# A change to a kernel

A Trainium2 kernel in raw Bass. Each change is traced through the code before it is run; then its result is given, and at the end why.

## The inputs

From the reference program:

~~~python
kernel_name = 'mk_xattn_seq_d2_seqx_r8_27a5d9'
~~~

The reference program's inputs, by name, type and shape:

~~~text
x: float32 [32, 64, 512]
ctx_4096: float32 [32, 64, 512]
mask_Bx1x4096_ff1: float32 [32, 1, 512]
L0_xattn_Wq: float32 [512, 512]
L0_xattn_Aq: float32 [512, 16]
L0_xattn_Bq: float32 [16, 512]
L0_xattn_Wk: float32 [512, 128]
L0_xattn_Ak: float32 [512, 16]
L0_xattn_Bk: float32 [16, 128]
L0_xattn_Wv: float32 [512, 128]
L0_xattn_Av: float32 [512, 16]
L0_xattn_Bv: float32 [16, 128]
L0_xattn_Wo: float32 [512, 512]
L0_xattn_Ao: float32 [512, 16]
L0_xattn_Bo: float32 [16, 512]
L1_xattn_W_in: float32 [192, 64]
L1_xattn_b_in: float32 [192]
L1_xattn_W_out: float32 [64, 64]
L1_xattn_b_out: float32 [64]
~~~

## The kernel

This version passes the check below. Parts that the changes do not touch are left out, as marked.

~~~python
from contextlib import ExitStack
import concourse.bass as bass
from concourse import mybir
F32 = mybir.dt.float32
F32R = mybir.dt.float32r
BF16 = mybir.dt.bfloat16
ACT = mybir.ActivationFunctionType
ALU = mybir.AluOpType
AX_X = mybir.AxisListType.X
N, S, H = 32, 64, 512
PAIRS = N // 2
P = 128
KT = H // P
NKV, REP, HD = 8, 4, 16
R = 16
CH, NC, NH1, HD1 = 64, 8, 8, 8
QD = 32
SCALE0 = HD ** -0.5
SCALE1 = HD1 ** -0.5
LORA = 2.0
EPS = 1e-5
PARTS = 3
MROWS = 32 * PARTS
UNITS1, UNITS0 = NC, 4
UNITS = UNITS1 + UNITS0
RING = 4
LOWS = 16
LOW = LOWS * P + 2 * P + 2 * H
CONSTS = 24 + QD + S
SROWS = 3 * QD
def low_factors(t, n):
    a = t[:, n * P:(n + 1) * P]
    right = LOWS * P
    if n < 2 * KT:
        return a, t[:, right + (n % 2) * P:right + (n % 2 + 1) * P], P
    right += 2 * P + (0 if n < 3 * KT else H)
    return a, t[:, right:right + H], H
def build(nc, xT, xn, cT, cn, mask, wq, wkv, wo, low, w1, consts, folds, fold1, ones1, b1v, w1bias, out):
    with ExitStack() as ctx:
        def sb(name, shape, dt=F32):
            return ctx.enter_context(nc.sbuf_tensor(name, shape, dt))
        def ps(name, dt=F32):
            return ctx.enter_context(nc.psum_tensor(name, [P, H], dt))
        def sem(name):
            return ctx.enter_context(nc.semaphore(name))
        masked_dram = nc.dram_tensor("masked_rows", (PAIRS, 2 * NC, 2, 2 * CH), BF16, kind="Internal").ap()
        k0_dram = nc.dram_tensor("k0_parts", (2, P, 2 * S), F32, kind="Internal").ap()
        q0_dram = nc.dram_tensor("q0_parts", (2, P, REP * 2 * S), F32, kind="Internal").ap()
        wq_sb = sb("wq_sb", [P, KT, REP, P])
        wkv_sb = sb("wkv_sb", [P, KT, 2, P])
        wo_sb = sb("wo_sb", [P, REP, H])
        woh = sb("woh", [P, REP, H], F32R)
        wol = sb("wol", [P, REP, H], F32R)
        low_sb = sb("low_sb", [P, LOW])
        w1_sb = sb("w1_sb", [P, 3, P])
        consts_sb = sb("consts_sb", [P, CONSTS])
        b1v_sb = sb("b1v_sb", [S, 1])
        w1bias_sb = sb("w1bias_sb", [S, P])
        b1_sb = consts_sb[:, 0:4]
# ... lines 60 to 66 left out
        folds_sb = sb("folds_sb", [P, 18, P], BF16)
# ... lines 68 to 72 left out
        masked_sb = sb("masked_sb", [N, 2, NC, 2, CH], BF16)
# ... lines 74 to 94 left out
        o0 = sb("o0", [P, REP, 2, S])
# ... lines 96 to 125 left out
        SN = [ps("sn0"), ps("sn1")]
        ST = [ps("st0"), ps("st1")]
        PR = [ps("pr0"), ps("pr1")]
        PV = [ps("pv0"), ps("pv1")]
        ld_first = sem("ld_first")
        ld_wkv = sem("ld_wkv")
        ld_wq = sem("ld_wq")
        ld_wo = sem("ld_wo")
        ld_mask = sem("ld_mask")
        ld_fold = sem("ld_fold")
        ld_v1b = sem("ld_v1b")
        ld_bias = sem("ld_bias")
        ld_x = sem("ld_x")
        ld_c = sem("ld_c")
# ... lines 140 to 145 left out
        ld_qk1 = sem("ld_qk1")
        st_km = sem("st_km")
        st_k0 = sem("st_k0")
        st_q0 = sem("st_q0")
        st_out = sem("st_out")
        set_mask = sem("set_mask")
        set_w = sem("set_w")
        set_bias = sem("set_bias")
        set_wo = sem("set_wo")
        set_pool = sem("set_pool")
        set_low = sem("set_low")
        pe_kv0 = sem("pe_kv0")
        pe_q0 = sem("pe_q0")
        pe_sn = sem("pe_sn")
        pe_qk1 = sem("pe_qk1")
        pe_v1 = sem("pe_v1")
        pe_mt = sem("pe_mt")
        pe_st = sem("pe_st")
        pe_pv = sem("pe_pv")
        pe_o1 = sem("pe_o1")
        pe_o0 = sem("pe_o0")
        ac_q0h = sem("ac_q0h")
        ac_k0h = sem("ac_k0h")
# ... lines 169 to 180 left out
        dv_p0 = sem("dv_p0")
        dv_qk1l = sem("dv_qk1l")
        dv_s1 = sem("dv_s1")
        dv_r1 = sem("dv_r1")
        dv_n1 = sem("dv_n1")
        dv_r0 = sem("dv_r0")
        dv_n0 = sem("dv_n0")
# ... lines 188 to 197 left out
        fold1, folds = (a.bitcast(BF16) for a in (fold1, folds))
        BANK_MM = dict(start=True, stop=True)
        block = ctx.enter_context(nc.Block())
        def after(eng, signal, count):
            if not isinstance(count, int) or count > 0:
                eng.wait_ge(signal, count)
        @block.sync
        def _(sp):
            def load_x(j):
                sp.dma_start(xT_sb[:], xT[bass.ds(j * P, P)]).then_inc(ld_x, 16)
            def load_c(j):
                sp.dma_start(cT_sb[:], cT[bass.ds(j * P, P)]).then_inc(ld_c, 16)
            def load_cn(j):
                sp.dma_start(cn_sb[:], cn[bass.ds(j * P, P), :]).then_inc(ld_cn, 16)
            def load_rows(j):
                sp.dma_start(xn_sb[:], xn[bass.ds(j * P, P), :]).then_inc(ld_xn, 16)
                for n in range(2):
                    sp.dma_start(mk_sb[n * S:(n + 1) * S, :],
                                 mask[bass.ds(j * 2 + n, 1), :].to_broadcast([S, H])).then_inc(ld_mk, 16)
            def part_out(dram, m, part, ready, j, stored):
                sp.wait_ge(ready, j + 1)
                sp.dma_start(dram[m], part).then_inc(stored, 16)
            def stack(dst, dram, order, stored, j, done):
                sp.wait_ge(stored, j * 32 + 32)
                for k, m in enumerate(order):
                    sp.dma_start(dst[k * QD:(k + 1) * QD],
                                 dram[m].rearrange("(a p) n -> p a n", a=4)).then_inc(done, 16)
            def spread_qk1(j):
                after(sp, po_m1, j * 8)
                for m, (own, other, dst) in enumerate(((q1h, q1l, qs1), (k1l, k1h, ks1))):
                    sp.wait_ge(ac_qk1h, j * 2 + m + 1)
                    sp.wait_ge(dv_qk1l, j * 2 + m + 1)
                    for n in range(2):
                        rows, moved = slice(n * S, (n + 1) * S), slice((1 - n) * S, (2 - n) * S)
                        sp.dma_start(dst[rows, n, :], own[rows, :].bitcast(F32)).then_inc(ld_qk1, 16)
                        sp.dma_start(dst[moved, n, :], other[rows, :].bitcast(F32)).then_inc(ld_qk1, 16)
            def load_masked(j):
                sp.dma_start(fold1_sb[MROWS:MROWS + PARTS].rearrange("p a c n h t -> p (a c n h t)"),
                             masked_dram[bass.ds(j, 1)].rearrange("o a n k -> o (a n k)")
                             .to_broadcast([PARTS, 4 * NC * 2 * CH])).then_inc(ld_km, 16)
            for n in range(2):
                sp.dma_start(mask_sb[n * PAIRS:(n + 1) * PAIRS],
                             mask.rearrange("(j n) h -> n j h", n=2)[n]).then_inc(ld_mask, 16)
            load_cn(0)
            sp.dma_start(w1_sb[:], w1).then_inc(ld_first, 16)
            sp.dma_start(consts_sb[:], consts).then_inc(ld_first, 16)
            for hp in range(2):
                for g in range(2):
                    sp.dma_start(fold1_sb[:, hp, g * 4:(g + 1) * 4].rearrange("p c n h t -> p (c n h t)"),
                                 fold1[:, hp]).then_inc(ld_fold, 16)
            for g in range(2):
                sp.dma_start(mT1[:, g, :], folds[:, 16, :]).then_inc(ld_fold, 16)
            sp.dma_start(w1bias_sb[:], w1bias).then_inc(ld_bias, 16)
            sp.dma_start(b1v_sb[:], b1v).then_inc(ld_bias, 16)
            sp.wait_ge(set_mask, 2)
            for n in range(2):
                sp.dma_start(masked_dram[:, :, n, :], masked_sb[n * PAIRS:(n + 1) * PAIRS]
                             .rearrange("p a c h t -> p (a c) (h t)")).then_inc(st_km, 16)
            load_c(0)
            sp.wait_ge(st_km, 16 * 2)
            sp.wait_ge(ld_fold, 16 * 7)
            load_masked(0)
            load_x(0)
            spread_qk1(0)
            sp.wait_ge(pe_v1, 1)
            load_cn(1)
            load_rows(0)
            def step(i, more, more_cn):
                if more:
                    sp.wait_ge(pe_kv0, i + 1)
                    load_c(i + 1)
                after(sp, ld_k0, i * 48)
                part_out(k0_dram, 0, k0h[:].bitcast(F32).rearrange("p b t -> p (b t)"), ac_k0h, i, st_k0)
                part_out(k0_dram, 1, k0l[:].bitcast(F32).rearrange("p b t -> p (b t)"), dv_k0l, i, st_k0)
                after(sp, po_kb0, i * 2)
                stack(ks0[:].rearrange("p a b t -> p a (b t)"), k0_dram, (0, 0, 1), st_k0, i, ld_k0)
                after(sp, ld_q0, i * 48)
                part_out(q0_dram, 0, q0h[:].bitcast(F32).rearrange("p b r q -> p (b r q)"), ac_q0h, i, st_q0)
                part_out(q0_dram, 1, q0l[:].bitcast(F32).rearrange("p b r q -> p (b r q)"), dv_q0l, i, st_q0)
                if more:
                    sp.wait_ge(pe_q0, i + 1)
                    load_x(i + 1)
                stack(qs0[:].bitcast(F32).rearrange("p a b m -> p a (b m)"), q0_dram, (0, 1, 0), st_q0, i, ld_q0)
                if more:
                    spread_qk1(i + 1)
                after(sp, dv_out, i)
                if not isinstance(i, int) or i > 0:
                    sp.dma_start(out[bass.ds((i - 1) * P, P), :], res[:]).then_inc(st_out, 16)
                    load_rows(i)
                if more:
                    sp.wait_ge(pe_st, i * UNITS + UNITS1)
                    load_masked(i + 1)
                if more_cn:
                    sp.wait_ge(pe_v1, i + 2)
                    load_cn(i + 2)
# ... lines 293 to 301 left out
        def _(pe):
            mm = nc.tensor.matmul
            def project_q1(j):
                pe.wait_ge(ld_cn, j * 16 + 16)
                mm(PR[0][:], w1_sb[:, 0], cn_sb[:], **BANK_MM).then_inc(pe_qk1, 1)
            def project_k1():
                mm(PR[1][:], w1_sb[:, 1], cn_sb[:], **BANK_MM).then_inc(pe_qk1, 1)
            def project_v1(j, a, b):
                if a == 0:
                    after(pe, ac_ex, j * UNITS - 1)
                for c in range(a, b):
                    for dup in range(2):
                        last = mm(ST[0][dup * CH:(dup + 1) * CH, c * S:(c + 1) * S],
                                  cn_sb[:, c * CH:(c + 1) * CH], w1_sb[:, 2, dup * S:(dup + 1) * S], **BANK_MM)
                if b == NC:
                    last.then_inc(pe_v1, 1)
            pe.wait_ge(ld_first, 16 * 2)
            project_q1(0)
            project_k1()
            project_v1(0, 0, NC)
            banks = SN
            pe.wait_ge(set_low, 16)
            for n in range(LOWS):
                a, b, w = low_factors(low_sb, n)
                if n >= 2:
                    pe.wait_ge(set_w, n - 1)
                mm(banks[n % 2][:, 0:w], a, b, **BANK_MM).then_inc(set_bias, 1)
            pe.wait_ge(ld_bias, 16 * 2)
            mm(PV[0][:, 0:1], w1bias_sb[:], b1v_sb[:], **BANK_MM).then_inc(set_bias, 1)
            pe.wait_ge(set_w, LOWS + 1)
            pe.wait_ge(ld_fold, 16 * 7)
            def step(i, first, more):
                def maxima1(c):
                    if c < 2:
                        after(pe, ac_w0, i * 2)
                    else:
                        pe.wait_ge(dv_mx, i * UNITS + c - 1)
                    for hp in range(2):
                        o = SN[c % 2][:, hp * 256:(hp + 1) * 256]
                        mm(o, qm1h[:, c, 2 * hp:2 * hp + 2, :].rearrange("p h q -> p (h q)"),
                           kb1h[:, c].rearrange("p a t -> p (a t)"), start=True, stop=False)
                        last = mm(o, negc_sb, fold1_sb[:, 0, c].rearrange("p n h t -> p (n h t)"),
                                  start=False, stop=True)
                    last.then_inc(pe_sn, 1)
                def maxima0(u):
                    b, rp = u // 2, u % 2
                    pe.wait_ge(dv_mx, i * UNITS + UNITS1 + u - 1)
                    mm(SN[u % 2][:], q0h[:, b, 2 * rp:2 * rp + 2, :].rearrange("p r q -> p (r q)"),
                       kb0h[:, b].rearrange("p g t -> p (g t)"), **BANK_MM).then_inc(pe_sn, 1)
                def project_q0(r):
                    for k in range(KT):
                        last = mm(PV[1][:, r * P:(r + 1) * P], wq_sb[:, k, r, :], xT_sb[:, k, :],
                                  start=(k == 0), stop=(k == KT - 1))
                    if r == REP - 1:
                        last.then_inc(pe_q0, 1)
                pe.wait_ge(ld_c, i * 16 + 16)
                after(pe, dv_n1, i * 2 - 1)
                for k in range(KT):
                    mm(PV[0][:, 0:P], wkv_sb[:, k, 0, :], cT_sb[:, k, :], start=(k == 0), stop=(k == KT - 1))
                pe.wait_ge(ac_m1, i * 16 + 8)
                pe.wait_ge(ld_km, i * 16 + 16)
                maxima1(0)
                for b in range(2):
                    for k in range(KT):
                        for dup in range(2):
                            last = mm(PV[0][dup * S:(dup + 1) * S, P + b * S:P + (b + 1) * S],
                                      cT_sb[:, k, b * S:(b + 1) * S], wkv_sb[:, k, 1, dup * S:(dup + 1) * S],
                                      start=(k == 0), stop=(k == KT - 1))
                last.then_inc(pe_kv0, 1)
                maxima1(1)
                if not first:
                    outputs1(i - 1)
                maxima1(2)
                pe.wait_ge(ld_x, i * 16 + 16)
                after(pe, dv_n1, i * 2)
                project_q0(0)
                maxima1(3)
                project_q0(1)
                pe.wait_ge(ac_m1, i * 16 + 16)
                maxima1(4)
                project_q0(2)
                maxima1(5)
                project_q0(3)
                maxima1(6)
                if more:
                    after(pe, dv_y, i)
                    project_q1(i + 1)
                maxima1(7)
                if not first:
                    outputs0(i - 1, 0)
                pe.wait_ge(po_kb0, i * 2 + 1)
                pe.wait_ge(ac_q0h, i + 1)
                maxima0(0)
                maxima0(1)
                pe.wait_ge(dv_p1, i * 5 + 5)
                mt = ST[1][:].bitcast(BF16)
                for g in range(2):
                    nc.tensor.transpose(mt[0:MROWS, g * P:(g + 1) * P], m1p[:, g].rearrange("p a m -> p (a m)"),
                                        ident_sb).then_inc(pe_mt, 1)
                if not first:
                    outputs0(i - 1, 1)
                def scores1(c):
                    if c == 0:
# ... lines 405 to 409 left out
                    for n in range(2):
                        o = ST[c % 2][:, n * 256:(n + 1) * 256]
                        kh = kb1h[:, c, 2 * n:2 * n + 2, :].rearrange("p h t -> p (h t)")
                        kx = kx1[:, c, 2 * n:2 * n + 2, :].rearrange("p h t -> p (h t)")
                        mm(o, kh, qm1h[:, c].rearrange("p h q -> p (h q)"), start=True, stop=False)
                        mm(o, kx, qx1[:, c, n].rearrange("p h q -> p (h q)"), start=False, stop=False)
                        for hp in range(2):
                            last = mm(o[:, hp * P:(hp + 1) * P],
                                      fold1_sb[:, hp, c, n].rearrange("p h t -> p (h t)"),
                                      mT1[:, c // 4, :], start=False, stop=(hp == 1))
                    last.then_inc(pe_st, 1)
                def values1(c):
                    if c == 0:
# ... lines 423 to 426 left out
                    for n in range(2):
                        for h in range(4):
                            last = mm(PV[c // 4][h * QD:(h + 1) * QD,
                                                 (n * 4 + c % 4) * CH:(n * 4 + c % 4 + 1) * CH],
                                      v1b[:, c, n, h, :],
                                      pT[:, c % RING, (n * 4 + h) * CH:(n * 4 + h + 1) * CH], **BANK_MM)
                    last.then_inc(pe_pv, 1)
                for c in range(NC):
                    scores1(c)
# ... lines 436 to 446 left out
                def scores0(u):
# ... lines 448 to 453 left out
                    for j in range(2):
# ... lines 455 to 458 left out
                        for rp in range(2):
                            last = mm(o[:, rp * P:(rp + 1) * P], fold0_sb[:, b, rp, pair, :], mT0[:],
                                      start=False, stop=(rp == 1))
                    last.then_inc(pe_st, 1)
                def values0(u):
                    pe.wait_ge(ac_ex, i * UNITS + UNITS1 + u + 1)
                    b = u // 2
                    for j in range(2):
                        pair = 2 * (u % 2) + j
                        rows = slice(pair * QD, (pair + 1) * QD)
                        pt = pT[:, u % RING, j * 256:(j + 1) * 256]
                        mm(SN[0][rows, b * 256:(b + 1) * 256], v0b[:, b, pair, :], pt, **BANK_MM)
                        last = mm(SN[1][rows, b * 256:(b + 1) * 256], ones0_sb, pt, **BANK_MM)
                    last.then_inc(pe_pv, 1)
                scores0(0)
                values1(NC - 1)
# ... lines 475 to 482 left out
            def outputs1(j):
                pe.wait_ge(dv_n1, j * 2 + 2)
                if not isinstance(j, int) or j < PAIRS - 1:
                    pe.wait_ge(ac_qk1h, j * 2 + 4)
                    pe.wait_ge(dv_qk1l, j * 2 + 4)
                for n in range(2):
                    last = mm(PR[0][n * S:(n + 1) * S, :], w1o_sb, o1n[:, n].rearrange("p g q -> p (g q)"),
                              **BANK_MM)
                last.then_inc(pe_o1, 1)
            def outputs0(j, half):
                if half == 0:
                    pe.wait_ge(ac_o0h, j + 1)
                    pe.wait_ge(po_o0l, j + 1)
                for r in (2 * half, 2 * half + 1):
                    oh = o0h[:, r].rearrange("p b q -> p (b q)")
                    ol = o0l[:, r].rearrange("p b q -> p (b q)")
                    mm(PR[1][:], oh, woh[:, r, :], start=(r == 0), stop=False)
                    mm(PR[1][:], oh, wol[:, r, :], start=False, stop=False)
                    last = mm(PR[1][:], ol, woh[:, r, :], start=False, stop=(r == REP - 1))
                if half == 1:
                    last.then_inc(pe_o0, 1)
            step(0, True, True)
            pe.wait_ge(set_wo, 2)
            with pe.Fori(1, PAIRS - 1) as i:
                step(i, False, True)
            step(PAIRS - 1, False, False)
            outputs1(PAIRS - 1)
            outputs0(PAIRS - 1, 0)
            outputs0(PAIRS - 1, 1)
        @block.scalar
        def _(act):
            f = nc.scalar.activation
            act.wait_ge(set_pool, 1)
            act.dma_start(low_sb[0:R, :], low).then_inc(set_low, 16)
            act.dma_start(wkv_sb[:], wkv).then_inc(ld_wkv, 16)
            act.dma_start(wq_sb[:], wq).then_inc(ld_wq, 16)
            act.dma_start(v1b[:], ones1).then_inc(ld_v1b, 16)
            act.dma_start(folds_sb[:], folds).then_inc(ld_fold, 16)
            act.dma_start(wo_sb[:], wo).then_inc(ld_wo, 16)
            def high_q1(j):
                after(act, ac_m1, j * 16)
                after(act, ld_qk1, j * 128)
                act.wait_ge(pe_qk1, j * 2 + 1)
                f(q1h[:], PR[0][:], ACT.Identity, bias=b1_sb[:, 0:1]).then_inc(ac_qk1h, 1)
            def high_k1(j):
                act.wait_ge(pe_qk1, j * 2 + 2)
                f(k1h[:], PR[1][:], ACT.Identity, bias=b1_sb[:, 1:2]).then_inc(ac_qk1h, 1)
            def mask_high1(j, group, a, b):
                chunks = slice(group * 4, group * 4 + 4)
                for m in range(a, b):
                    src, dst, sel = ((q1h, qm1h, selq_sb), (k1h, kb1h, selk_sb))[m // 4]
                    act.wait_ge(ac_qk1h, j * 2 + 2)
                    f(dst[:, chunks, m % 4, :],
                      src[:].bitcast(F32).rearrange("p (c q) -> p c q", c=NC)[:, chunks], ACT.Copy,
                      scale=sel[:, m % 4:m % 4 + 1]).then_inc(ac_m1, 1)
            def copy_v1(j):
                act.wait_ge(pe_v1, j + 1)
                for dup in range(2):
                    rows = slice(dup * CH, (dup + 1) * CH)
                    f(v1b[rows, :, :, :, dup * HD1:(dup + 1) * HD1].rearrange("p c n h d -> p c (n h) d"),
                      ST[0][rows].rearrange("p (c m d) -> p c m d", c=NC, d=HD1), ACT.Copy).then_inc(ac_v1, 1)
            def high_o0(j):
                act.wait_ge(dv_n0, j + 1)
                f(o0h[:].rearrange("p r b q -> p (r b q)"), o0[:].rearrange("p r b q -> p (r b q)"),
                  ACT.Copy).then_inc(ac_o0h, 1)
            act.wait_ge(ld_first, 16 * 2)
            high_q1(0)
            high_k1(0)
            mask_high1(0, 0, 0, 8)
            mask_high1(0, 1, 0, 8)
            act.wait_ge(ld_v1b, 16)
            copy_v1(0)
            def step(i, first, more):
                act.wait_ge(pe_kv0, i + 1)
                after(act, ld_k0, i * 48)
                f(k0h[:].rearrange("p b t -> p (b t)"), PV[0][:, 0:P], ACT.Copy).then_inc(ac_k0h, 1)
                if first:
                    act.wait_ge(set_pool, 2)
                for dup in range(2):
                    rows = slice(dup * S, (dup + 1) * S)
                    f(v0b[rows, :, :, dup * HD:(dup + 1) * HD],
                      PV[0][rows, P:2 * P].rearrange("p (b m d) -> p b m d", b=2, m=4),
                      ACT.Copy).then_inc(ac_v0, 1)
                if not first:
                    high_o0(i - 1)
                act.wait_ge(pe_q0, i + 1)
                after(act, ld_q0, i * 48)
                f(q0h[:].rearrange("p b r q -> p r b q"),
                  PV[1][:].rearrange("p (r b q) -> p r b q", r=REP, b=2), ACT.Copy).then_inc(ac_q0h, 1)
                if more:
                    high_q1(i + 1)
                mt = ST[1][:].bitcast(BF16)
                act.wait_ge(pe_mt, i * 3 + 2)
                for g in range(2):
                    f(mT1[0:MROWS, g, :], mt[0:MROWS, g * P:(g + 1) * P], ACT.Copy).then_inc(ac_mt, 1)
                def exps(u):
                    act.wait_ge(pe_st, i * UNITS + u + 1)
                    if u < RING:
                        after(act, pe_pv, i * UNITS)
                    else:
                        act.wait_ge(pe_pv, i * UNITS + u - RING + 1)
                    f(pT[:, u % RING, :], ST[u % 2][:], ACT.Exp,
                      scale=SCALE1 if u < UNITS1 else SCALE0).then_inc(ac_ex, 1)
                for u in range(UNITS1):
                    exps(u)
                    if more and u == 0:
                        high_k1(i + 1)
                    if more and u >= 4:
                        mask_high1(i + 1, 0, 2 * (u - 4), 2 * (u - 4) + 2)
                    if u == 4:
                        act.wait_ge(pe_mt, i * 3 + 3)
                        f(mT0[:], SN[0][:].bitcast(BF16)[0:MROWS, 0:P], ACT.Copy).then_inc(ac_mt, 1)
                for u in range(UNITS0):
                    exps(UNITS1 + u)
                    if more and u < UNITS0 - 1:
                        mask_high1(i + 1, 1, u, u + 1)
                act.wait_ge(pe_pv, i * UNITS + UNITS)
                after(act, dv_n0, i)
                f(sum0[:], SN[1][:], ACT.Copy).then_inc(ac_w0, 1)
                f(w0[:], SN[0][:], ACT.Copy).then_inc(ac_w0, 1)
                if more:
                    copy_v1(i + 1)
                if more:
                    mask_high1(i + 1, 1, 3, 8)
            step(0, True, True)
            with act.Fori(1, PAIRS - 1) as i:
                step(i, False, True)
            step(PAIRS - 1, False, False)
            high_o0(PAIRS - 1)
        @block.gpsimd
        def _(pool):
            g = nc.gpsimd
            g.memset(low_sb[:], 0.0).then_inc(set_pool, 1)
            g.memset(v0b[:], 0.0).then_inc(set_pool, 1)
            g.memset(minus_half[:], -0.5).then_inc(set_pool, 1)
            def set_out(dst, src, sel, blocks, width, done):
                shape = [src.shape[0], blocks, sel.shape[1], width]
                g.tensor_tensor(dst, src.unsqueeze(2).to_broadcast(shape),
                                sel.unsqueeze(1).unsqueeze(3).to_broadcast(shape), ALU.mult).then_inc(done, 1)
            def set_low1(j, group):
                chunks = slice(group * 4, group * 4 + 4)
                pool.wait_ge(ld_qk1, j * 128 + 128)
                for n in range(2):
                    set_out(qx1[:, chunks, n], qs1[:, n].rearrange("p (c q) -> p c q", c=NC)[:, chunks], selq_sb,
                            4, CH, po_m1)
                for n in range(2):
                    set_out(kx1[:, chunks, 2 * n:2 * n + 2],
                            ks1[:, n].rearrange("p (c t) -> p c t", c=NC)[:, chunks], selh_sb, 4, CH, po_m1)
            pool.wait_ge(ld_first, 16 * 2)
            set_low1(0, 0)
            set_low1(0, 1)
            pool.wait_ge(set_pool, 3)
            def low_o0(j):
                pool.wait_ge(ac_o0h, j + 1)
                g.tensor_tensor(o0l[:], o0[:], o0h[:].bitcast(F32), ALU.subtract).then_inc(po_o0l, 1)
            def residual(j):
                pool.wait_ge(ld_xn, j * 16 + 16)
                pool.wait_ge(dv_y, j + 1)
                g.tensor_tensor(y[:], y1[:], xn_sb[:], ALU.add).then_inc(po_y, 1)
            def deviation(j):
                pool.wait_ge(dv_st, j * 2 + 2)
                g.tensor_tensor(rstd[:], vare[:], minus_half[:], ALU.pow).then_inc(po_rstd, 1)
            def step(i, first, more):
                pool.wait_ge(ac_k0h, i + 1)
                set_out(kb0h[:], k0h[:].bitcast(F32), sel0_sb, 2, S, po_kb0)
                if not first:
                    low_o0(i - 1)
                    residual(i - 1)
                pool.wait_ge(ld_k0, i * 48 + 48)
                set_out(kx0[:].rearrange("p a b g t -> p (a b) g t"), ks0[:].rearrange("p a b t -> p (a b) t"),
                        selg_sb, 8, S, po_kb0)
                if not first:
                    deviation(i - 1)
                if more:
                    for group in range(2):
                        pool.wait_ge(pe_st, i * UNITS + 4 * group + 4)
                        set_low1(i + 1, group)
            step(0, True, True)
            with pool.Fori(1, PAIRS - 1) as i:
                step(i, False, True)
            step(PAIRS - 1, False, False)
            low_o0(PAIRS - 1)
            residual(PAIRS - 1)
            deviation(PAIRS - 1)
        @block.vector
        def _(dve):
            v = nc.vector
            dve.wait_ge(ld_mask, 16 * 2)
            for hp in range(2):
                v.tensor_scalar(masked_sb[:, hp], mask_sb[:].rearrange("p (c t) -> p c t", c=NC).unsqueeze(2)
                                .to_broadcast([N, NC, 2, CH]), 0.0, None, ALU.is_le).then_inc(set_mask, 1)
            def low_qk1(j):
                after(dve, ld_qk1, j * 128)
                for m, (hi, lo) in enumerate(((q1h, q1l), (k1h, k1l))):
                    dve.wait_ge(ac_qk1h, j * 2 + m + 1)
                    v.scalar_tensor_tensor(out=lo[:], in0=PR[m][:], scalar=b1_sb[:, m:m + 1],
                                           in1=hi[:].bitcast(F32), op0=ALU.add,
                                           op1=ALU.subtract).then_inc(dv_qk1l, 1)
            dve.wait_ge(ld_first, 16 * 2)
            low_qk1(0)
            whole = [wkv_sb[:, k, s, :] for k in range(KT) for s in range(2)]
            whole += [wq_sb[:, k].rearrange("p r m -> p (r m)") for k in range(KT)]
            whole += [wo_sb[:, r, :] for r in range(REP)]
            for n, w in enumerate(whole):
                dve.wait_ge(*((ld_wkv, 16) if n < 2 * KT else (ld_wq, 16) if n < 3 * KT else (ld_wo, 16)))
                dve.wait_ge(set_bias, n + 1)
                cols = P if n < 2 * KT else H
                v.scalar_tensor_tensor(out=w, in0=SN[n % 2][:, 0:cols], scalar=LORA, in1=w, op0=ALU.mult,
                                       op1=ALU.add).then_inc(set_w, 1)
            dve.wait_ge(set_bias, LOWS + 1)
            v.tensor_tensor(b1_sb[:, 3:4], PV[0][:, 0:1], b1_sb[:, 2:3], ALU.add).then_inc(set_w, 1)
            flat = "p r n -> p (r n)"
            dve.wait_ge(set_w, LOWS + 1)
            v.tensor_copy(woh[:].rearrange(flat), wo_sb[:].rearrange(flat)).then_inc(set_wo, 1)
            dve.wait_ge(set_wo, 1)
            v.tensor_tensor(wol[:].rearrange(flat), wo_sb[:].rearrange(flat), woh[:].bitcast(F32).rearrange(flat),
                            ALU.subtract).then_inc(set_wo, 1)
            def alone():
                dve.wait_ge(ld_mask, 16)
            def split3(m, p, r, done, at):
                v.tensor_copy(p[0], m).then_inc(done, 1)
                dve.wait_ge(done, at + 1)
                v.tensor_tensor(r[0], m, p[0], ALU.subtract).then_inc(done, 1)
                dve.wait_ge(done, at + 2)
                v.tensor_copy(p[1], r[0]).then_inc(done, 1)
                dve.wait_ge(done, at + 3)
                v.tensor_tensor(r[1], r[0], p[1], ALU.subtract).then_inc(done, 1)
                dve.wait_ge(done, at + 4)
                v.tensor_copy(p[2], r[1]).then_inc(done, 1)
            def reciprocal0(j, a, b):
                dve.wait_ge(ac_w0, j * 2 + 1)
                for k in range(a, b):
                    v.reciprocal(rec0[:, k * P:(k + 1) * P], sum0[:, k * P:(k + 1) * P]).then_inc(dv_r0, 1)
            def normalise0(j):
                dve.wait_ge(ac_w0, j * 2 + 2)
                dve.wait_ge(dv_r0, j * 4 + 4)
                v.tensor_tensor(o0[:].rearrange("p r b q -> p b r q"),
                                w0[:].rearrange("p (b r q) -> p b r q", b=2, r=REP),
                                rec0[:].rearrange("p (b r q) -> p b r q", b=2, r=REP),
                                ALU.mult).then_inc(dv_n0, 1)
            def masked_y(j):
                dve.wait_ge(pe_o1, j + 1)
                dve.wait_ge(ld_mk, j * 32 + 32)
                v.scalar_tensor_tensor(out=y1[:], in0=PR[0][:], scalar=b1_sb[:, 3:4], in1=mk_sb[:], op0=ALU.add,
                                       op1=ALU.mult).then_inc(dv_y, 1)
            def sum_z(j):
                dve.wait_ge(po_y, j + 1)
                dve.wait_ge(pe_o0, j + 1)
                v.tensor_tensor(z[:], PR[1][:], y[:], ALU.add).then_inc(dv_z, 1)
            def statistics(j):
                dve.wait_ge(dv_z, j + 1)
                v.bn_stats(stats[:], z[:]).then_inc(dv_bn, 1)
                alone()
                dve.wait_ge(dv_bn, j + 1)
                v.bn_aggr(mv[:], stats[:]).then_inc(dv_st, 1)
                dve.wait_ge(dv_st, j * 2 + 1)
                v.tensor_scalar(vare[:], mv[:, 1:2], EPS, None, ALU.add).then_inc(dv_st, 1)
            def normalise(j):
                dve.wait_ge(po_rstd, j + 1)
                after(dve, st_out, j * 16)
                v.tensor_scalar(res[:], z[:], mv[:, 0:1], rstd[:, 0:1], ALU.subtract,
                                ALU.mult).then_inc(dv_out, 1)
            def step(i, first, more):
                for u in range(UNITS1):
                    if u < 4 and not first:
                        reciprocal0(i - 1, u, u + 1)
                    dve.wait_ge(pe_sn, i * UNITS + u + 1)
                    v.tensor_reduce(m1[:, u // 4, (u % 4) * 8:(u % 4) * 8 + 8],
                                    SN[u % 2][:].rearrange("p (m t) -> p m t", t=CH), AX_X,
                                    ALU.max).then_inc(dv_mx, 1)
                    if u == 3 and not first:
                        normalise0(i - 1)
                    if u == 4 and not first:
                        masked_y(i - 1)
                    if u == 3:
                        dve.wait_ge(ac_v0, i * 2 + 2)
                        after(dve, ld_k0, i * 48)
                        v.tensor_tensor(k0l[:].rearrange("p b t -> p (b t)"), PV[0][:, 0:P],
                                        k0h[:].bitcast(F32).rearrange("p b t -> p (b t)"),
                                        ALU.subtract).then_inc(dv_k0l, 1)
                dve.wait_ge(dv_mx, i * UNITS + UNITS1)
                split3(m1[:], [m1p[:, :, k, :] for k in range(PARTS)], [m1r[:, k] for k in range(2)], dv_p1,
                       i * 5)
                for u in range(UNITS0):
                    dve.wait_ge(pe_sn, i * UNITS + UNITS1 + u + 1)
                    v.tensor_reduce(m0[:, u * NKV:(u + 1) * NKV],
                                    SN[u % 2][:].rearrange("p (m t) -> p m t", t=S), AX_X,
                                    ALU.max).then_inc(dv_mx, 1)
                    if u == 1 and not first:
                        sum_z(i - 1)
                    if u == 1:
                        dve.wait_ge(ac_q0h, i + 1)
                        after(dve, ld_q0, i * 48)
                        v.tensor_tensor(q0l[:].rearrange("p b r q -> p r b q"),
                                        PV[1][:].rearrange("p (r b q) -> p r b q", r=REP, b=2),
                                        q0h[:].bitcast(F32).rearrange("p b r q -> p r b q"),
                                        ALU.subtract).then_inc(dv_q0l, 1)
                    if u == 2 and more:
                        low_qk1(i + 1)
                dve.wait_ge(dv_mx, i * UNITS + UNITS)
                split3(m0[:], [m0p[:, k, :] for k in range(PARTS)], [m0r[:, k] for k in range(2)], dv_p0,
                       i * 5)
                if not first:
                    statistics(i - 1)
                if not first:
                    normalise(i - 1)
                for k in range(2):
                    alone()
                    dve.wait_ge(pe_pv, i * UNITS + 4 * k + 4)
                    v.stream_shuffle(sum1[:], PV[k][:], [j % 16 + 16 for j in range(32)]).then_inc(dv_s1, 1)
                    dve.wait_ge(dv_s1, i * 2 + k + 1)
                    v.reciprocal(rec1[:], sum1[:]).then_inc(dv_r1, 1)
                    dve.wait_ge(dv_r1, i * 2 + k + 1)
                    v.tensor_tensor(o1n[:, :, k, :], PV[k][:].rearrange("p (n q) -> p n q", n=2),
                                    rec1[:].rearrange("p (n q) -> p n q", n=2), ALU.mult).then_inc(dv_n1, 1)
            step(0, True, True)
            with dve.Fori(1, PAIRS - 1) as i:
# ... lines 800 to 807 left out
def lay_out(inp):
    import numpy as np
    def bf16(a):
        return (np.asarray(a, np.float32).view(np.uint32) >> 16).astype(np.uint16)
    x, c = np.asarray(inp["x"]), np.asarray(inp["ctx_4096"])
    def turned(a):
        return np.ascontiguousarray(a.reshape(PAIRS, P, KT, P).transpose(0, 3, 2, 1)).reshape(PAIRS * P, KT, P)
    def by_r(a, axis):
        s = a.shape
        a = a.reshape(s[:axis] + (NKV, REP, HD) + s[axis + 1:])
        return np.swapaxes(a, axis, axis + 1).reshape(s)
    def by_half(a):
        return a.reshape(-1, 4, 2, HD).transpose(0, 2, 1, 3).reshape(-1, P)
# ... lines 821 to 832 left out
    C = 64
    w1 = []
# ... lines 835 to 848 left out
    biases = [np.tile(b, 2).reshape(P, 1) for b in (bin_[0:C], bin_[C:2 * C], bout, np.zeros(C, np.float32))]
# ... lines 850 to 862 left out
    folds = np.zeros((P, 18, P), np.float32)
# ... lines 864 to 886 left out
def kernel(**inputs):
    import concourse.bacc as _bacc
    from concourse.bass_utils import run_bass_kernel_spmd as _run
    nc = _bacc.Bacc("TRN2", target_bir_lowering=False, num_devices=1)
    arrays = lay_out(inputs)
    args = {k: nc.dram_tensor(f"in_{k}", a.shape, mybir.dt.from_np(a.dtype), kind="ExternalInput").ap()
            for k, a in arrays.items()}
    out = nc.dram_tensor("out", (N * S, H), F32, kind="ExternalOutput").ap()
    build(nc, out=out, **args)
    r = _run(nc, [{f"in_{k}": a for k, a in arrays.items()}], core_ids=[0])
    return r.results[0]["out"].reshape(N, S, H)
~~~

## The check

Each version is built for the chip and then run in the instruction-level simulator with its race detector on. The run must end, and the outputs must be finite and agree with the reference within bounds. A version can fail by a data race, a semaphore race, a deadlock, NaN or inf, wrong values, a read of memory that it has not written, or a refusal by the build. The simulator fills memory that was never written with NaN and refuses most reads of bytes that still belong to an earlier tile.

## Change 1, to the kernel above

~~~diff
--- before.py
+++ after.py
@@ -153,6 +153,7 @@
         set_bias = sem("set_bias")
         set_wo = sem("set_wo")
         set_pool = sem("set_pool")
+        set_clear = sem("set_clear")
         set_low = sem("set_low")
         pe_kv0 = sem("pe_kv0")
         pe_q0 = sem("pe_q0")
@@ -235,30 +236,30 @@
                 sp.dma_start(fold1_sb[MROWS:MROWS + PARTS].rearrange("p a c n h t -> p (a c n h t)"),
                              masked_dram[bass.ds(j, 1)].rearrange("o a n k -> o (a n k)")
                              .to_broadcast([PARTS, 4 * NC * 2 * CH])).then_inc(ld_km, 16)
+            load_cn(0)
+            sp.dma_start(w1_sb[:], w1).then_inc(ld_first, 16)
+            sp.dma_start(consts_sb[:], consts).then_inc(ld_first, 16)
             for n in range(2):
                 sp.dma_start(mask_sb[n * PAIRS:(n + 1) * PAIRS],
                              mask.rearrange("(j n) h -> n j h", n=2)[n]).then_inc(ld_mask, 16)
-            load_cn(0)
-            sp.dma_start(w1_sb[:], w1).then_inc(ld_first, 16)
-            sp.dma_start(consts_sb[:], consts).then_inc(ld_first, 16)
+            sp.dma_start(w1bias_sb[:], w1bias).then_inc(ld_bias, 16)
+            sp.dma_start(b1v_sb[:], b1v).then_inc(ld_bias, 16)
+            load_c(0)
+            sp.wait_ge(set_mask, 2)
+            for n in range(2):
+                sp.dma_start(masked_dram[:, :, n, :], masked_sb[n * PAIRS:(n + 1) * PAIRS]
+                             .rearrange("p a c h t -> p (a c) (h t)")).then_inc(st_km, 16)
+            spread_qk1(0)
             for hp in range(2):
                 for g in range(2):
                     sp.dma_start(fold1_sb[:, hp, g * 4:(g + 1) * 4].rearrange("p c n h t -> p (c n h t)"),
                                  fold1[:, hp]).then_inc(ld_fold, 16)
             for g in range(2):
                 sp.dma_start(mT1[:, g, :], folds[:, 16, :]).then_inc(ld_fold, 16)
-            sp.dma_start(w1bias_sb[:], w1bias).then_inc(ld_bias, 16)
-            sp.dma_start(b1v_sb[:], b1v).then_inc(ld_bias, 16)
-            sp.wait_ge(set_mask, 2)
-            for n in range(2):
-                sp.dma_start(masked_dram[:, :, n, :], masked_sb[n * PAIRS:(n + 1) * PAIRS]
-                             .rearrange("p a c h t -> p (a c) (h t)")).then_inc(st_km, 16)
-            load_c(0)
             sp.wait_ge(st_km, 16 * 2)
             sp.wait_ge(ld_fold, 16 * 7)
             load_masked(0)
             load_x(0)
-            spread_qk1(0)
             sp.wait_ge(pe_v1, 1)
             load_cn(1)
             load_rows(0)
@@ -319,16 +320,18 @@
             project_q1(0)
             project_k1()
             project_v1(0, 0, NC)
-            banks = SN
+            def low_product(n, bank):
+                a, b, w = low_factors(low_sb, n)
+                mm(bank[:, 0:w], a, b, **BANK_MM).then_inc(set_bias, 1)
             pe.wait_ge(set_low, 16)
-            for n in range(LOWS):
-                a, b, w = low_factors(low_sb, n)
+            for n in range(3 * KT):
                 if n >= 2:
                     pe.wait_ge(set_w, n - 1)
-                mm(banks[n % 2][:, 0:w], a, b, **BANK_MM).then_inc(set_bias, 1)
+                low_product(n, SN[n % 2])
+            pe.wait_ge(set_w, 3 * KT - 1)
             pe.wait_ge(ld_bias, 16 * 2)
-            mm(PV[0][:, 0:1], w1bias_sb[:], b1v_sb[:], **BANK_MM).then_inc(set_bias, 1)
-            pe.wait_ge(set_w, LOWS + 1)
+            mm(SN[0][:, 0:1], w1bias_sb[:], b1v_sb[:], **BANK_MM).then_inc(set_bias, 1)
+            pe.wait_ge(set_w, 2 * KT)
             pe.wait_ge(ld_fold, 16 * 7)
             def step(i, first, more):
                 def maxima1(c):
@@ -358,6 +361,8 @@
                 after(pe, dv_n1, i * 2 - 1)
                 for k in range(KT):
                     mm(PV[0][:, 0:P], wkv_sb[:, k, 0, :], cT_sb[:, k, :], start=(k == 0), stop=(k == KT - 1))
+                if first:
+                    pe.wait_ge(set_w, 3 * KT + 1)
                 pe.wait_ge(ac_m1, i * 16 + 8)
                 pe.wait_ge(ld_km, i * 16 + 16)
                 maxima1(0)
@@ -371,6 +376,10 @@
                 maxima1(1)
                 if not first:
                     outputs1(i - 1)
+                else:
+                    pe.wait_ge(dv_qk1l, 2)
+                    for n in range(2):
+                        low_product(3 * KT + n, PR[n])
                 maxima1(2)
                 pe.wait_ge(ld_x, i * 16 + 16)
                 after(pe, dv_n1, i * 2)
@@ -379,10 +388,16 @@
                 project_q0(1)
                 pe.wait_ge(ac_m1, i * 16 + 16)
                 maxima1(4)
+                if first:
+                    for n in range(2, 4):
+                        pe.wait_ge(set_w, 3 * KT + n)
+                        low_product(3 * KT + n, PR[n % 2])
                 project_q0(2)
                 maxima1(5)
                 project_q0(3)
                 maxima1(6)
+                if first:
+                    pe.wait_ge(set_w, LOWS + 1)
                 if more:
                     after(pe, dv_y, i)
                     project_q1(i + 1)
@@ -507,18 +522,20 @@
                 step(i, False, True)
             step(PAIRS - 1, False, False)
             outputs1(PAIRS - 1)
-            outputs0(PAIRS - 1, 0)
-            outputs0(PAIRS - 1, 1)
+            pe.wait_ge(dv_n0, PAIRS)
+            for k in range(REP):
+                last = mm(PR[1][:], o0[:, k].rearrange("p b q -> p (b q)"), wo_sb[:, k, :], start=(k == 0),
+                          stop=(k == REP - 1))
+            last.then_inc(pe_o0, 1)
         @block.scalar
         def _(act):
             f = nc.scalar.activation
             act.wait_ge(set_pool, 1)
+            act.wait_ge(set_clear, 1)
             act.dma_start(low_sb[0:R, :], low).then_inc(set_low, 16)
             act.dma_start(wkv_sb[:], wkv).then_inc(ld_wkv, 16)
             act.dma_start(wq_sb[:], wq).then_inc(ld_wq, 16)
             act.dma_start(v1b[:], ones1).then_inc(ld_v1b, 16)
-            act.dma_start(folds_sb[:], folds).then_inc(ld_fold, 16)
-            act.dma_start(wo_sb[:], wo).then_inc(ld_wo, 16)
             def high_q1(j):
                 after(act, ac_m1, j * 16)
                 after(act, ld_qk1, j * 128)
@@ -552,6 +569,8 @@
             mask_high1(0, 1, 0, 8)
             act.wait_ge(ld_v1b, 16)
             copy_v1(0)
+            act.dma_start(folds_sb[:], folds).then_inc(ld_fold, 16)
+            act.dma_start(wo_sb[:], wo).then_inc(ld_wo, 16)
             def step(i, first, more):
                 act.wait_ge(pe_kv0, i + 1)
                 after(act, ld_k0, i * 48)
@@ -608,11 +627,10 @@
             with act.Fori(1, PAIRS - 1) as i:
                 step(i, False, True)
             step(PAIRS - 1, False, False)
-            high_o0(PAIRS - 1)
         @block.gpsimd
         def _(pool):
             g = nc.gpsimd
-            g.memset(low_sb[:], 0.0).then_inc(set_pool, 1)
+            g.memset(low_sb[:, 0:LOW // 2], 0.0).then_inc(set_pool, 1)
             g.memset(v0b[:], 0.0).then_inc(set_pool, 1)
             g.memset(minus_half[:], -0.5).then_inc(set_pool, 1)
             def set_out(dst, src, sel, blocks, width, done):
@@ -661,12 +679,12 @@
             with pool.Fori(1, PAIRS - 1) as i:
                 step(i, False, True)
             step(PAIRS - 1, False, False)
-            low_o0(PAIRS - 1)
             residual(PAIRS - 1)
             deviation(PAIRS - 1)
         @block.vector
         def _(dve):
             v = nc.vector
+            v.memset(low_sb[:, LOW // 2:], 0.0).then_inc(set_clear, 1)
             dve.wait_ge(ld_mask, 16 * 2)
             for hp in range(2):
                 v.tensor_scalar(masked_sb[:, hp], mask_sb[:].rearrange("p (c t) -> p c t", c=NC).unsqueeze(2)
@@ -680,23 +698,26 @@
                                            op1=ALU.subtract).then_inc(dv_qk1l, 1)
             dve.wait_ge(ld_first, 16 * 2)
             low_qk1(0)
-            whole = [wkv_sb[:, k, s, :] for k in range(KT) for s in range(2)]
-            whole += [wq_sb[:, k].rearrange("p r m -> p (r m)") for k in range(KT)]
-            whole += [wo_sb[:, r, :] for r in range(REP)]
-            for n, w in enumerate(whole):
-                dve.wait_ge(*((ld_wkv, 16) if n < 2 * KT else (ld_wq, 16) if n < 3 * KT else (ld_wo, 16)))
-                dve.wait_ge(set_bias, n + 1)
-                cols = P if n < 2 * KT else H
-                v.scalar_tensor_tensor(out=w, in0=SN[n % 2][:, 0:cols], scalar=LORA, in1=w, op0=ALU.mult,
+            def whole(w, n, bank, loaded):
+                dve.wait_ge(loaded, 16)
+                dve.wait_ge(set_bias, n + 1 if n < 3 * KT else n + 2)
+                v.scalar_tensor_tensor(out=w, in0=bank[:, 0:w.shape[1]], scalar=LORA, in1=w, op0=ALU.mult,
                                        op1=ALU.add).then_inc(set_w, 1)
-            dve.wait_ge(set_bias, LOWS + 1)
-            v.tensor_tensor(b1_sb[:, 3:4], PV[0][:, 0:1], b1_sb[:, 2:3], ALU.add).then_inc(set_w, 1)
-            flat = "p r n -> p (r n)"
-            dve.wait_ge(set_w, LOWS + 1)
-            v.tensor_copy(woh[:].rearrange(flat), wo_sb[:].rearrange(flat)).then_inc(set_wo, 1)
-            dve.wait_ge(set_wo, 1)
-            v.tensor_tensor(wol[:].rearrange(flat), wo_sb[:].rearrange(flat), woh[:].bitcast(F32).rearrange(flat),
-                            ALU.subtract).then_inc(set_wo, 1)
+            for n in range(2 * KT):
+                whole(wkv_sb[:, n // 2, n % 2, :], n, SN[n % 2], ld_wkv)
+            for n in range(2 * KT, 3 * KT):
+                whole(wq_sb[:, n - 2 * KT].rearrange("p r m -> p (r m)"), n, SN[n % 2], ld_wq)
+            dve.wait_ge(set_bias, 3 * KT + 1)
+            v.tensor_tensor(b1_sb[:, 3:4], SN[0][:, 0:1], b1_sb[:, 2:3], ALU.add).then_inc(set_w, 1)
+            def whole_out(r):
+                whole(wo_sb[:, r, :], 3 * KT + r, PR[r % 2], ld_wo)
+            def split_out():
+                flat = "p r n -> p (r n)"
+                dve.wait_ge(set_w, LOWS + 1)
+                v.tensor_copy(woh[:].rearrange(flat), wo_sb[:].rearrange(flat)).then_inc(set_wo, 1)
+                dve.wait_ge(set_wo, 1)
+                v.tensor_tensor(wol[:].rearrange(flat), wo_sb[:].rearrange(flat),
+                                woh[:].bitcast(F32).rearrange(flat), ALU.subtract).then_inc(set_wo, 1)
             def alone():
                 dve.wait_ge(ld_mask, 16)
             def split3(m, p, r, done, at):
@@ -750,6 +771,8 @@
                     v.tensor_reduce(m1[:, u // 4, (u % 4) * 8:(u % 4) * 8 + 8],
                                     SN[u % 2][:].rearrange("p (m t) -> p m t", t=CH), AX_X,
                                     ALU.max).then_inc(dv_mx, 1)
+                    if u in (1, 2, 4, 5) and first:
+                        whole_out({1: 0, 2: 1, 4: 2, 5: 3}[u])
                     if u == 3 and not first:
                         normalise0(i - 1)
                     if u == 4 and not first:
@@ -782,9 +805,10 @@
                 dve.wait_ge(dv_mx, i * UNITS + UNITS)
                 split3(m0[:], [m0p[:, k, :] for k in range(PARTS)], [m0r[:, k] for k in range(2)], dv_p0,
                        i * 5)
-                if not first:
+                if first:
+                    split_out()
+                else:
                     statistics(i - 1)
-                if not first:
                     normalise(i - 1)
                 for k in range(2):
                     alone()
~~~

### Trace

1. The diff, in order.
- New semaphore `set_clear`.
- SP prologue reordered: `load_cn(0)`, `w1`, `consts` first; the `ld_bias` loads, `load_c(0)` and `spread_qk1(0)` come ahead of the six `ld_fold` loads.
- PE prologue: 12 low products in SN, and the bias matmul moves from PV[0] to SN[0].
- PE step 0: a wait on `set_w` 13, four low products in PR[0]/PR[1], a wait on `set_w` 17.
- PE tail: four fp32 matmuls of `o0` and `wo_sb` into PR[1] replace `outputs0`.
- ACT: a wait on `set_clear`; the `folds` and `wo` loads move after `copy_v1(0)`; the last `high_o0` is gone.
- Pool: the memset covers half of `low_sb`; the last `low_o0` is gone.
- DVE: the other half memset, `whole`, `whole_out` in step 0 at u = 1, 2, 4, 5, and `split_out` after `split3(m0)`.

2. `low_sb` clearing. LOW = 2048+256+1024 = 3328, so the halves are columns 0:1664 and 1664:3328, disjoint and complete. ACT waits `set_pool` 1 and `set_clear` 1 before the DMA that writes rows 0:16. PE waits `set_low` 16 before any read. Pool's first increment is the `low_sb` memset, and the skill's SBUF page allows both engines to write SBUF. Closed.

3. SP order: can `spread_qk1(0)` hang ahead of the fold loads? It waits `ac_qk1h` 1, 2 and `dv_qk1l` 1, 2. ACT reaches `high_q1(0)` after both memsets and `ld_first`. PE's `project_q1(0)` needs `ld_first` 32 and `ld_cn` 16, both issued earlier. DVE needs `ld_mask` 32 and `ld_first` 32, also issued earlier. None of these needs `ld_fold`. The `set_mask` 2 wait follows the mask loads, so it is met.

4. `ld_fold` total: 4 + 2 from SP and 1 from ACT make 7, so 112 still needs every one. ACT's share now follows `copy_v1(0)`, which needs `pe_v1` 1 and `ld_v1b` 16. PE's `project_v1(0)` precedes PE's own wait on `ld_fold`. No cycle. `load_masked(0)` overwrites rows 96:99 of `fold1_sb` only after 112, so it cannot collide with the fold loads. Readers of `folds_sb` seen in print are PE operands after that wait; the lines that name the views are left out.

5. PE prologue counts. For n = 2, PE waits `set_w` 1 (SN[0] read by DVE n = 0). For n = 7 it waits 6. For n = 11 it waits 10. Then `set_w` 11 means DVE n = 10, the last reader of SN[0], has finished; the bias matmul writes SN[0] while DVE n = 11 reads SN[1], a different bank. `set_bias` becomes 13, and DVE waits 3*KT+1 = 13. DVE's add brings `set_w` to 13. Operands: SN[0] column in PSUM, `b1_sb` in SBUF, so only one PSUM input. `set_w` 8 before step 0 covers `wkv_sb`.

6. Step 0, SN reuse: could `maxima1(0)` overwrite the bias column early? `pe.wait_ge(set_w, 3 * KT + 1)` is 13, past the add that reads SN[0] and past DVE n = 11 on SN[1]. It also covers `wq_sb` (12) for `project_q0`. The k projection in PV[0] ahead of this wait no longer shares its bank with the bias.

7. First PR products. PR[0] and PR[1] hold q1 and k1, read by ACT `high_q1`/`high_k1` and by DVE `low_qk1`. PE waits `dv_qk1l` 2; each of those DVE instructions first waited `ac_qk1h` 1 and 2. Both readers are therefore done. Products 12 and 13 bring `set_bias` to 14 and 15. DVE `whole` at n = 12 waits n+2 = 14, at n = 13 waits 15. Matches.

8. Second pair. PE waits `set_w` 12+2 = 14 and then 15. `set_w` is 13 after the bias, 14 after `whole_out(0)` (PR[0]), 15 after `whole_out(1)` (PR[1]). Products 14 and 15 give `set_bias` 16 and 17; DVE waits 16 at u = 4 and 17 at u = 5. `set_w` ends at 17, and PE waits LOWS+1 = 17 before `project_q1(1)` writes PR[0]. PR[1]'s later writer comes after the same wait.

9. Does the interleaving deadlock?
- DVE at u = 1 needs `pe_sn` 2, then `set_bias` 14; PE issues both with no `dv_mx` wait between.
- DVE at u = 2 needs `pe_sn` 3; `maxima1(2)` needs `dv_mx` 1. Met.
- PE's wait for `set_w` 15 sits after `maxima1(4)`, so DVE has `pe_sn` 5 available; `whole_out(1)` at u = 2 needs nothing later.
- DVE at u = 3 waits `ac_v0` 2, which ACT raises after `pe_kv0` 1, issued before `maxima1(1)`.
- DVE at u = 5 needs `maxima1(5)`, which waits `dv_mx` 4. PE's wait for 17 follows `maxima1(6)`, which waits `dv_mx` 5; `whole_out(3)` needs only `set_bias` 17.
- `ld_wo` is issued by ACT before its step. No cycle.

10. Removed early wait. DVE formerly waited `set_w` 17 in the prologue, which fenced `b1_sb[:, 3:4]` for `masked_y`. Now `split_out` waits 17 in step 0, and `masked_y(0)` runs in step 1. The same-engine fence that the Trainium skill's VectorE page asks for is kept. `woh` is read only after `set_wo` 1 there. PE waits `set_wo` 2 before its loop, and `outputs0(0)` lies in that loop; `split_out` waits on nothing PE does after step 0.

11. PE tail. `dv_n0` 16 is `normalise0(15)`; its call is in left-out lines, but the prior version's `high_o0(15)` waited for the same count. Shapes: `o0[:, k]` is [128, 2, 64], flattened to [128, 128]; `wo_sb[:, k, :]` is [128, 512]; output [128, 512] fp32 is one bank. Both inputs are plain fp32, as `wq_sb` and `xT_sb` are. `wo_sb` is whole by `set_w` 17. Is PR[1] free? `sum_z(14)` read it in DVE's last step, and `statistics(14)` waited `dv_z` 15 there, before any pass-15 normalisation. `start` at k = 0 and `stop` at 3 form one group. `pe_o0` reaches 15+1 = 16, as `sum_z(15)` needs.

12. Removed tail waits. Pool's `low_o0(15)` waited `ac_o0h` 16, which also fenced `y`. `residual(15)` still waits `dv_y` 16, from `masked_y(15)`, later than the `dv_z` 15 wait. So `sum_z(14)` has finished reading `y`. In print only PE and pool waited on `ac_o0h`/`po_o0l`, and both final waits are removed together. Numerically, whole fp32 products carry at least the precision of the three split products.

13. Weighing. No count, bank or order is found broken. The riskiest new access is the low product into PR[0]/PR[1] amid step 0, closed by `pe.wait_ge(dv_qk1l, 2)` and then by `pe.wait_ge(set_w, 3 * KT + n)`. The remaining doubt lies in the left-out lines. The forecast is a pass.

Verdict before the run: it passes the check (chance of passing: 88 in 100).

### Result

The version passed the check.

## Why change 1 passed

A near version failed with a data race:

~~~text
RaceCondition: Single-core race (core 0)
READ(wo_sb) without proper synchronization with prior op WRITE(wo_sb) which is DVE instruction #21, but this READ is only synchronized with DVE instructions through #19.
Prior Instruction I-1936 : DVE TensorScalarPtr wait:S[set_bias]>=15 out=[dt.float32@wo_sb_set+512:[[2048, 128], [1, 512]]] in=[dt.float32@pr1_set:[[512, 128], [1, 512]], 2, dt.float32@wo_sb_set+512:[[2048, 128], [1, 512]]] op0=AluOpType.mult reverse0=False op1=AluOpType.add reverse1=False apply_transpose=False is_tensor_scalar_addr=False is_scalar_tensor_tensor=True is_tensor_tensor_scan=False negate_second_output=False  update:S[set_w]++1
[cut]
~~~

From that version to this one:

~~~diff
--- before.py
+++ after.py
@@ -773,5 +773,5 @@
                                     ALU.max).then_inc(dv_mx, 1)
                     if u in (1, 2, 4, 5) and first:
-                        whole_out((0, 1, 1, 2, 2, 3)[u])
+                        whole_out({1: 0, 2: 1, 4: 2, 5: 3}[u])
                     if u == 3 and not first:
                         normalise0(i - 1)
~~~

The riskiest place is the pairing of PE low products with DVE folds inside step 0. `whole_out({1: 0, 2: 1, 4: 2, 5: 3}[u])` calls each r once, so each fold meets its own product: `set_bias` 14, 15, 16, 17, in PR[0], PR[1], PR[0], PR[1]. It also touches each `wo_sb` slice once, so no fold reads what another wrote. `split_out` waits `set_w` 17 before reading the whole.

The near version's tuple `(0, 1, 1, 2, 2, 3)[u]` yields 1, 1, 2, 3 at u = 1, 2, 4, 5. Slice 1 is folded twice and slice 0 never. Counting DVE instructions (memset 1, masks 2, `low_qk1` 2, `whole` 12, bias add 1, then reductions) makes the u = 0 reduction #19 and the u = 1 fold #21. That is I-1936, with `set_bias` >= 15, `pr1_set` and `wo_sb_set+512`.

The reader is not named; likely it is the second `whole_out(1)`. Its u = 2 reduction needs `pe_sn` 3, and `maxima1(2)` waited only `dv_mx` 1, which is exactly #19. The message shows the rule at work: on VectorE a read needs a wait or an explicit drain that covers the earlier write, even on one engine.

The Trainium skill's VectorE page says an intervening DVE op removed the stale read it measured, and one reduction intervenes here. On a chip the unfolded slice 0 and doubly folded slice 1 would still give wrong weights (not run).

The trace in hindsight. The forecast was right. Steps 7 to 9 decided it: they match each product's `set_bias` count with its fold and show that PE and DVE never wait in a circle. Step 10 adds the `set_w` 17 wait before `split_out`. Steps 11 and 12 rested on left-out lines for the calls of `normalise0(15)` and `masked_y(15)`, and step 8 for the later writer of PR[1]; the pass settles these for the simulator. The trace never asked whether two folds could touch the same `wo_sb` slice, the fault of the near version.

To carry over. When a prologue loop over slices is scattered into a main loop through an index map, list the index for every trip: each slice must occur once and match the semaphore count of its producer. A repeated in-place update on VectorE also needs a wait or an explicit drain covering its own earlier write.
